# A change to a kernel

A Trainium2 kernel in raw Bass. Each change is traced through the code before it is run; then its result is given, and at the end why.

## The inputs

From the reference program:

~~~python
kernel_name = 'mk_seq_preln_d1_jaxref_r8_bb622b'
_drawn_inputs = setup_inputs
def setup_inputs(seed: int=0):
    np.random.seed(seed)
    _w = jnp.asarray
    def _L0_attn_setup():
        import jax, jax.numpy as jnp
        import numpy as np
        B, S, D, H = (4, 256, 128, 16)
        HD = D // H
        LN_EPS = 1e-05
        KERN_EPS = 1e-06
        def kernel_func(q, k):
            scores = jnp.einsum('bhqd,bhkd->bhqk', q, k) / jnp.sqrt(jnp.asarray(HD, q.dtype))
            w = jax.nn.relu(scores)
            return w / (jnp.sum(w, axis=-1, keepdims=True) + KERN_EPS)
        key = jax.random.key(seed)
        k1, k2, k3 = jax.random.split(key, 3)
        scale = 1.0 / np.sqrt(D)
        return {'x': jax.random.normal(k1, (B, S, D), dtype=jnp.float32), 'w_qkv': jax.random.normal(k2, (D, 3 * D), dtype=jnp.float32) * scale, 'w_out': jax.random.normal(k3, (D, D), dtype=jnp.float32) * scale, 'b_out': jnp.zeros((D,), dtype=jnp.float32), 'gamma': jnp.ones((D,), dtype=jnp.float32), 'beta': jnp.zeros((D,), dtype=jnp.float32)}
    _L0_attn_in = _L0_attn_setup()
    def _L0_ffn_setup():
        import jax, jax.numpy as jnp
        import numpy as np
        INPUT_SIZE = 128
        OUTPUT_SIZE = 128
        key = jax.random.key(seed)
        kx, kt, kp, ktn, kpn = jax.random.split(key, 5)
        x = jax.random.normal(kx, (8, 256, INPUT_SIZE), dtype=jnp.float32)
        theta = jax.random.normal(kt, (INPUT_SIZE, OUTPUT_SIZE), dtype=jnp.float32) * 0.02
        phi = jax.random.normal(kp, (INPUT_SIZE, OUTPUT_SIZE), dtype=jnp.float32) * 0.02
        theta_noise = jax.random.normal(ktn, (INPUT_SIZE, OUTPUT_SIZE), dtype=jnp.float32) * 0.01
        phi_noise = jax.random.normal(kpn, (INPUT_SIZE, OUTPUT_SIZE), dtype=jnp.float32) * 0.01
        return {'x': x, 'theta': theta, 'phi': phi, 'theta_noise': theta_noise, 'phi_noise': phi_noise}
    _L0_ffn_in = _L0_ffn_setup()
    _d = {'L0_attn_x': _L0_attn_in['x'], 'L0_attn_w_qkv': _L0_attn_in['w_qkv'], 'L0_attn_w_out': _L0_attn_in['w_out'], 'L0_attn_b_out': _L0_attn_in['b_out'], 'L0_attn_gamma': _L0_attn_in['gamma'], 'L0_attn_beta': _L0_attn_in['beta'], 'L0_ffn_theta': _L0_ffn_in['theta'], 'L0_ffn_phi': _L0_ffn_in['phi'], 'L0_ffn_theta_noise': _L0_ffn_in['theta_noise'], 'L0_ffn_phi_noise': _L0_ffn_in['phi_noise']}
    _x0 = _d['L0_attn_x']
    _d['L0_attn_x'] = jax.random.normal(jax.random.fold_in(jax.random.key(seed), 1), (1, 2048, 128), dtype=_x0.dtype)
    del _x0
    return _d
def setup_inputs(seed=0):
    import zlib
    import numpy as np
    out = dict(_drawn_inputs(seed))
    spreads = {'L0_attn_b_out': (0.0, 0.1), 'L0_attn_gamma': (1.0, 0.2), 'L0_attn_beta': (0.0, 0.1)}
    factors = {'L0_ffn_theta': 8.0, 'L0_ffn_theta_noise': 8.0}
    for name, (base, spread) in spreads.items():
        noise = np.random.default_rng([zlib.crc32(name.encode()), seed]).standard_normal(out[name].shape)
        drawn = base * np.exp(spread * noise) if base else spread * noise
        out[name] = jnp.asarray(drawn.astype(out[name].dtype))
    for name, factor in factors.items():
        out[name] = (out[name] * factor).astype(out[name].dtype)
    return out
~~~

## The kernel

This version passes the check below. Parts that the changes do not touch are left out, as marked.

~~~python
import math
from contextlib import ExitStack
import concourse.bass as bass
from concourse import mybir
F32 = mybir.dt.float32
F32R = mybir.dt.float32r
ALU = mybir.AluOpType
ACT = mybir.ActivationFunctionType
P = 128
S, D, H = 2048, 128, 16
HD = D // H
NT = S // P
TPC = 4
NC = NT // TPC
CW = TPC * P
G = 4
HPG = H // G
VW = 32
STEPS = G * NT
W_STEPS = 4
WARM_UP = 9
PSUM_PAIRS = 3
LAG = 2
FIRST_BOTH_LATE = ((4, 11, 13, 15), (3, 8, 10, 12, 14), (3, 5, 8, 10), (5, 8, 11, 13))
DVE_BOTH_LATE = ((), (), (12,), (3,))
BOTH_LATE = ((3, 7, 11, 13, 15), (3, 5, 7, 9, 11, 15), (3, 7, 11, 15), (3, 7, 11, 15))
LN_EPS = 1e-5
DEN_EPS = 1e-6 * math.sqrt(HD)
TWO_PI = 2 * math.pi
ROUND = 1.5 * 2.0**23
TWO_PI_PARTS = (6.28125, 0.0019340515136718750, TWO_PI - 6.28125 - 0.0019340515136718750)
PI_BELOW = 3.1415925
NORM_SEQ = 2
POST_SEQ = 7
class Own:
    def __init__(self, engine, sem, base=0):
        self.engine, self.sem, self.base, self.n = engine, sem, base, 0
    def later(self, instruction):
        self.n += 1
        instruction.then_inc(self.sem, 1)
    def wait(self):
        self.engine.wait_ge(self.sem, self.base + self.n)
    def __call__(self, instruction):
        self.later(instruction)
        self.wait()
def block_kernel(nc, x, w_qkv, w_out, b_out, gamma, beta, theta, phi, theta_noise, phi_noise, out):
# ... lines 47 to 49 left out
    with ctx:
        def sb(name, shape, dt=F32):
            return ctx.enter_context(nc.sbuf_tensor(name, shape, dt))
        def sem(name):
            return ctx.enter_context(nc.semaphore(name))
# ... lines 55 to 61 left out
        k_head = sb("k_head", [P, CW], F32R)
        q_head = sb("q_head", [P, CW], F32R)
        low_rows = sb("low_rows", [P, 2])
# ... lines 65 to 72 left out
        k_rep = sb("k_rep", [P, G, S], F32R)
        q_rep = sb("q_rep", [P, G, CW], F32R)
# ... lines 75 to 82 left out
        pv_dram = nc.dram_tensor("pv_dram", [G, HPG, VW, CW], F32).ap()
        inverse_dram = nc.dram_tensor("inverse_dram", [H, CW], F32).ap()
# ... lines 85 to 110 left out
        eps_dram = nc.dram_tensor("eps_dram", [NT, P], F32).ap()
# ... lines 112 to 117 left out
        sc = [ctx.enter_context(nc.psum_tensor(f"sc{i}", [P, 2, CW], F32)) for i in range(PSUM_PAIRS)]
        pv = [ctx.enter_context(nc.psum_tensor(f"pv{i}", [P, CW], F32)) for i in range(2)]
# ... lines 120 to 125 left out
        w_rep_ready = sem("w_rep_ready")
# ... lines 127 to 134 left out
        rep_done = sem("rep_done")
        k_head_ready = sem("k_head_ready")
        q_head_ready = sem("q_head_ready")
        rep_ready = sem("rep_ready")
# ... lines 139 to 143 left out
        w3_ready = sem("w3_ready")
# ... lines 145 to 216 left out
        def k_turn(c):
            return (4, 1, 2, 3)[c]
        def chunk(c):
            return bass.ds(c * TPC, TPC)
        class Part:
            def __init__(self, j, half=None):
                self.j, self.half = j, half
                self.n = j if half is None else j + half
                self.lo, self.tiles = (0, TPC) if half is None else (2 * half, 2)
                self.own = (post_own[half or 0], POST_SEQ * (0 if half else j))
                if half is None:
                    self.o_bank = self.y_bank = pv[1]
                    self.x1_bank = pv[0]
                else:
                    self.pv_bank, self.o_bank = sc[half][:, 0, :], sc[half][:, 1, :]
                    self.y_bank = sc[2][:, half, :]
                    self.x1_bank = self.pv_bank
            def sl(self):
                return slice(self.lo, self.lo + self.tiles)
            def cols(self):
                return slice(self.lo * P, (self.lo + self.tiles) * P)
            def all(self):
                return range(self.lo, self.lo + self.tiles)
            def rows(self):
                return bass.ds(self.j * TPC + self.lo, self.tiles)
            def pieces(self):
                if self.half is None:
                    return [(2 * self.j + i, range(2 * i, 2 * i + 2), pv[1]) for i in range(2)]
                return [(2 * (self.j + self.half) + i, range(self.lo + i, self.lo + i + 1), bank)
                        for i, bank in enumerate((self.o_bank, self.y_bank))]
        def pair_bank(c, s, late):
            return (2 * (STEPS * c + s) + late) % PSUM_PAIRS
        def act_takes_both(c, s):
            return s % NT in (BOTH_LATE if c else FIRST_BOTH_LATE)[s // NT]
        def dve_takes_both(c, s):
            return c == 0 and s % NT in DVE_BOTH_LATE[s // NT]
        def row(v, d):
            return v[:, :].unsqueeze(1).to_broadcast([P, d, D])
        with nc.Block() as block:
            @block.sync
            def _(sp):
                def replicate_q(c, g):
                    for j in range(4):
                        src = q_lo if j % 2 else q_hi
                        sp.dma_start(
                            q_rep[j:P:4, g, :].bitcast(F32),
                            src[32 * g:32 * g + 32, bass.ds(c * CW, CW)].bitcast(F32),
                        ).then_inc(q_loaded[g], 16)
                def replicate_k(g, lo, n, done, parts=range(4)):
                    for j in parts:
                        src = k_lo if j // 2 else k_hi
                        sp.dma_start(
                            k_rep[j:P:4, g, lo:lo + n].bitcast(F32),
                            src[32 * g:32 * g + 32, lo:lo + n].bitcast(F32),
                        ).then_inc(done, 16)
                def store(part):
                    sp.wait_ge(x2_ready, part.n + 1 if part.half is None else part.j + 2 * part.half + 2)
                    sp.dma_start(out_v[:, part.rows(), :], x2[:, part.sl(), :]).then_inc(stored, 16)
                def save_values(c, g):
                    m = G * c + g
                    sp.wait_ge(pv_out, m + 1)
                    if g == 0 and c > 0:
                        sp.wait_ge(raw_loaded, 16 * c)
                        sp.wait_ge(sums_loaded, 16 * c)
                    sp.dma_start(pv_dram[g].rearrange("i v q -> (i v) q"), pv_sb[:, :]).then_inc(pv_saved, 16)
                def scale_values(c, groups):
# ... lines 283 to 294 left out
                    sp.dma_start(o_scale[0:HD * heads, :], inverse_dram[0:heads].unsqueeze(1).to_broadcast(
                        [heads, HD, CW])).then_inc(scale_loaded, 16)
                def next_queries(c, g):
                    if c == 0:
                        sp.wait_ge(q_lo_ready, c + 2)
                    for s in scores:
                        sp.wait_ge(s, STEPS * c + NT * (g + 1))
                    replicate_q(c + 1, g)
# ... lines 303 to 345 left out
            def _(pool):
# ... lines 347 to 354 left out
                def pad_v(g):
                    heads = slice(HPG * g, HPG * (g + 1))
                    nc.gpsimd.memset(v_sb[:, :, heads, HD + 1:VW], 0.0).then_inc(v_pad, 1)
                pad_v(0)
                def means(c):
                    return mv[:, chunk(c), 0:1].to_broadcast([P, TPC, D])
                def normalise_x(c):
                    pool.wait_ge(rstd_ready, c + 1)
                    nc.gpsimd.tensor_tensor(xn[:, chunk(c), :], x_sb[:, chunk(c), :],
                                            means(c), ALU.subtract).then_inc(centred, 1)
                    pool.wait_ge(centred, c + 1)
                    nc.gpsimd.tensor_tensor(xn[:, chunk(c), :], xn[:, chunk(c), :],
                                            rstd[:, chunk(c)].unsqueeze(2).to_broadcast([P, TPC, D]),
                                            ALU.mult).then_inc(xn_ready, 1)
                pool.wait_ge(q_lo_ready, 1)
                pool.wait_ge(var_ready, NC)
                for g in range(1, G):
                    pad_v(g)
                pool.wait_ge(rstd_ready, NC)
                nc.gpsimd.tensor_tensor(eps_std[:, :], var_eps[:, :], rstd[:, :], ALU.mult).then_inc(std_ready, 1)
                pool.wait_ge(std_ready, 1)
                nc.gpsimd.tensor_scalar(eps_std[:, :], eps_std[:, :], DEN_EPS, None,
                                        ALU.mult).then_inc(eps_std_ready, 1)
                pool.wait_ge(eps_std_ready, 1)
                pool.wait_ge(angles_ready, 1)
# ... lines 380 to 387 left out
                for c in range(NC):
                    if c < NC - 1:
                        nc.gpsimd.tensor_tensor(xn[:, chunk(c), :], xn[:, chunk(c), :], row(bout_b, TPC),
                                                ALU.add).then_inc(xb_ready, 1)
                    pool.wait_ge(x_centred, c + 1)
                    nc.gpsimd.tensor_tensor(x_sb[:, chunk(c), :], x_sb[:, chunk(c), :], row(beta_b, TPC),
                                            ALU.add).then_inc(xb_ready, 1)
                def scale_o(c, groups):
                    rows = slice(0, HPG * HD * groups)
                    pool.wait_ge(raw_loaded, 16 * (c + 1))
                    pool.wait_ge(scale_loaded, 16 * (c + 1))
                    if c > 0:
                        pool.wait_ge(proj_done, c)
                    nc.gpsimd.tensor_tensor(oT[rows, :], o_raw[rows, :], o_scale[rows, :],
                                            ALU.mult).then_inc(oT_ready if groups == G else oT_three, 1)
                def mean_again(part):
                    pool.wait_ge(x1_ready, part.n + 1)
                    nc.gpsimd.tensor_tensor(x2[:, part.sl(), :], x1[:, part.sl(), :],
                                            mv[:, part.rows(), 0:1].to_broadcast([P, part.tiles, D]),
                                            ALU.add).then_inc(mean_back, 1)
                def finish(part):
                    mean_again(part)
                    for n, tiles, _ in part.pieces():
                        sl = slice(tiles.start, tiles.stop)
                        pool.wait_ge(sq_ready, n + 1)
                        nc.gpsimd.tensor_tensor(mag[:, sl, :], sq[:, sl, 0, :], sq[:, sl, 1, :],
                                                ALU.add).then_inc(sum_ready, 1)
                    pool.wait_ge(mag_ready, 2 * part.n + 2)
                    pool.wait_ge(mean_back, part.n + 1)
                    nc.gpsimd.tensor_tensor(x2[:, :, :], x2[:, :, :], mag[:, :, :], ALU.add).then_inc(x2_ready, 1)
                def centred_tail():
                    last = chunk(NC - 1)
# ... lines 420 to 425 left out
                    nc.gpsimd.tensor_tensor(wout_tail[:, 1, :], wout_tail[:, 0, :], gamma_b[:, :],
                                            ALU.mult).then_inc(tail_ready, 1)
                    pool.wait_ge(bias_centred, 1)
                    nc.gpsimd.tensor_tensor(x_tail[:, 0, :, :], xn[:, last, :], row(bias_tail, TPC),
                                            ALU.add).then_inc(x_tail_centred, 1)
                    pool.wait_ge(x_tail_centred, 1)
                    nc.gpsimd.tensor_tensor(x_tail[:, 1, :, :], x_tail[:, 0, :, :], row(gamma_b, TPC),
                                            ALU.mult).then_inc(tail_ready, 1)
                nc.gpsimd.memset(eps_col[:, :], LN_EPS).then_inc(eps_ready, 1)
                scale_o(0, G)
# ... lines 436 to 448 left out
            def _(act):
                def root(c):
                    act.wait_ge(var_ready, c + 1)
                    nc.scalar.activation(rstd[:, chunk(c)], inv_var[:, chunk(c)], ACT.Sqrt).then_inc(rstd_ready, 1)
                def take_xT(c):
                    act.wait_ge(xT_done, c + 2)
                    nc.scalar.copy(xT[:, c * CW:(c + 1) * CW], xT_bank[c]).then_inc(xT_ready, 1)
                def take_k(c):
                    act.wait_ge(k_done, k_turn(c))
                    nc.scalar.copy(k_hi[:, c * CW:(c + 1) * CW], k_bank[c]).then_inc(k_hi_ready, 1)
                def take_q(c):
                    act.wait_ge(q_done, c + 1)
                    nc.scalar.copy(q_hi[:, c * CW:(c + 1) * CW], q_bank[c]).then_inc(q_hi_ready, 1)
                def take_v(c):
                    act.wait_ge(v_done, c + 1)
                    act.wait_ge(var_ready, c + 1)
                    nc.scalar.activation(v_sb[:, chunk(c), :, HD],
                                         inv_var[:, chunk(c)].unsqueeze(2).to_broadcast([P, TPC, H]), ACT.Sqrt)
                    for t in range(TPC):
                        n = c * TPC + t
                        last = nc.scalar.activation(v_sb[:, n, :, 0:HD],
                                                    v_bank[c][:, t * P:(t + 1) * P].rearrange("p (h d) -> p h d", h=H),
                                                    ACT.Copy, scale=inv_var[:, n:n + 1])
                    last.then_inc(v_ready, 1)
                def take_head(head, bank, n, ready):
                    act.wait_ge(rep_done, n + 1)
                    nc.scalar.copy(head[:, :], bank).then_inc(ready, 1)
                act.dma_start(x_sb[:, 2:TPC, :], x_v[:, 2:TPC, :]).then_inc(x_second, 16)
                act.wait_ge(ident_ready, 1)
                nc.scalar.activation(spare_act[:, :], ident[:, 0:1], ACT.Sqrt)
                for half in range(2):
                    act.wait_ge(xT_done, half + 1)
                    cols = slice(half * 2 * P, (half + 1) * 2 * P)
                    nc.scalar.copy(xT[:, cols], xT_bank[0][:, half, 0:2 * P]).then_inc(xT_ready, 1)
                take_xT(1)
                take_head(k_head, sc[1][:, 0, :], 0, k_head_ready)
                take_head(q_head, pv[0][:, :], 1, q_head_ready)
                take_v(0)
                def relu_step(c, s):
                    early, late = sc[pair_bank(c, s, 0)], sc[pair_bank(c, s, 1)]
                    act.wait_ge(scores[0], STEPS * c + s + 1)
                    none = dve_takes_both(c, s)
                    nc.scalar.activation(w_buf[:, s % W_STEPS, 0, :], early[:, 0, :],
                                         ACT.Relu).then_inc(relu[0], 2 if none else 1)
                    if none:
                        return
                    act.wait_ge(scores[1], STEPS * c + s + 1)
                    n = 2 if act_takes_both(c, s) else 1
                    nc.scalar.activation(w_buf[:, s % W_STEPS, 2:2 + n, :], late[:, 0:n, :],
                                         ACT.Relu).then_inc(relu[0], 1)
                def take_pv(m, bank):
                    act.wait_ge(pv_done, m + 1)
                    act.wait_ge(pv_saved, 16 * m)
                    nc.scalar.copy(pv_sb[:, :], bank[:, :]).then_inc(pv_out, 1)
                def trig():
                    act.wait_ge(angles_ready, 1)
                    nc.scalar.activation(ffn_w[:, :, :], angles[:, 0:2, :], ACT.Sin).then_inc(trig_done, 1)
                def sine_table():
                    act.wait_ge(angles_ready, 1)
                    nc.scalar.activation(spare_act[:, :], angles[:, 0, 0:1], ACT.Sin)
                def sqrt_table():
                    nc.scalar.activation(spare_act[:, :], rstd[:, 0:1], ACT.Sqrt)
                def take_oT(part):
                    last = slice((G - 1) * HPG * HD, P)
                    act.wait_ge(oT_done, part.half + 1)
                    nc.scalar.copy(oT[last, part.cols()],
                                   part.o_bank[last, 0:part.tiles * P]).then_inc(oT_ready, 1)
                def post_root(part):
                    act.wait_ge(iv_ready[0], part.n + 1)
                    nc.scalar.activation(rs_p[:, part.sl()], iv_p[:, 0, part.sl()], ACT.Sqrt).then_inc(rs_ready, 1)
                def take_x1T(part):
                    act.wait_ge(x1T_done, part.n + 1)
                    nc.scalar.copy(x1T[:, part.cols()], part.x1_bank[:, 0:part.tiles * P]).then_inc(x1T_ready, 1)
                def square(part, i):
                    n, tiles, bank = part.pieces()[i]
                    act.wait_ge(ffn_done, n + 1)
                    nc.scalar.activation(sq[:, tiles.start:tiles.stop, :, :].rearrange("p t c d -> p (t c d)"),
                                         bank[:, 0:len(tiles) * 2 * D], ACT.Square).then_inc(sq_ready, 1)
                def magnitude(part, i):
                    n, tiles, _ = part.pieces()[i]
                    if i == 0:
                        act.wait_ge(iv_ready[1], part.n + 1)
                    act.wait_ge(sum_ready, n + 1)
                    for t in tiles:
                        last = nc.scalar.activation(mag[:, t, :], mag[:, t, :], ACT.Sqrt, scale=iv_p[:, 1, t:t + 1])
                    last.then_inc(mag_ready, 1)
                def after_pass(j):
                    part = Part(j)
                    return [((1, 4), lambda: post_root(part)), ((1, 13), lambda: take_x1T(part)),
                            ((2, 5), lambda: square(part, 0)), ((2, 9), lambda: square(part, 1)),
                            ((2, 13), lambda: magnitude(part, 0)), ((3, 5), lambda: magnitude(part, 1))]
                def run_pass(c, hooks):
                    for g in range(G):
                        for k in range(NT):
                            relu_step(c, NT * g + k)
                            if k == 1 and not c == g == 0:
                                take_pv(G * c + g - 1, pv[(g + 1) % 2])
                            for at, hook in hooks:
                                if at == (g, k):
                                    hook()
# ... lines 549 to 561 left out
                for part in halves:
                    nc.scalar.copy(pv_sb[:, part.cols()], pv[1][:, part.cols()]).then_inc(pv_out, 1)
                def tail_root(part):
                    act.wait_ge(tail_var, part.half + 1)
                    nc.scalar.activation(std_p[:, part.sl()], mv_p[:, part.sl(), 1], ACT.Sqrt,
                                         bias=eps_col[:, :]).then_inc(tail_std, 1)
# ... lines 568 to 576 left out
            def _(dve):
# ... lines 578 to 585 left out
                rows(nc.vector.tensor_scalar_mul(low_rows[:, :], low_rows[:, :], -1.0))
                def statistics(c):
                    dve.wait_ge(x_loaded[c], 16)
                    for t in range(c * TPC, (c + 1) * TPC):
                        if t == 2:
                            dve.wait_ge(x_second, 16)
                        last = nc.vector.bn_stats(stats[:, t, :], x_sb[:, t, :])
                    last.then_inc(stats_own, 1)
                def variance(c):
                    dve.wait_ge(stats_own, c + 1)
                    for t in range(c * TPC, (c + 1) * TPC):
                        last = nc.vector.bn_aggr(mv[:, t, :], stats[:, t, :])
                    own(last)
                    own(nc.vector.tensor_scalar_add(var_eps[:, chunk(c)], mv[:, chunk(c), 1], LN_EPS))
                    nc.vector.reciprocal(inv_var[:, chunk(c)], var_eps[:, chunk(c)]).then_inc(var_ready, 1)
                def low_part(lo, hi, hi_ready, lo_ready, c, bank, turn):
                    cols = slice(c * CW, (c + 1) * CW)
                    dve.wait_ge(hi_ready, turn)
                    nc.vector.tensor_tensor(lo[:, cols], bank, hi[:, cols].bitcast(F32),
                                            ALU.subtract).then_inc(lo_ready, 1)
                def take_k(c):
                    low_part(k_lo, k_hi, k_hi_ready, k_lo_ready, c, k_bank[c], k_turn(c))
                def take_q(c):
                    low_part(q_lo, q_hi, q_hi_ready, q_lo_ready, c, q_bank[c], c + 1)
                def low_rows_of(out, head, bank, n, ready):
                    dve.wait_ge(ready, 1)
                    nc.vector.scalar_tensor_tensor(out=out, in0=head[:, :].bitcast(F32), scalar=low_rows[:, n:n + 1],
                                                   in1=bank, op0=ALU.mult, op1=ALU.add).then_inc(rep_ready, 1)
                def take_weights():
                    centred_w = sc[2][:, 1, 0:3 * D].rearrange("p (h c d) -> p c h d", h=H, c=3)
                    dve.wait_ge(w_centred, 1)
                    for n in (1, 0):
                        nc.vector.tensor_copy(w_rep[:, n, :].rearrange("p (h d j) -> p h d j", h=HPG, j=4),
                                              centred_w[:, n, 0:HPG].unsqueeze(3).to_broadcast([P, HPG, HD, 4])
                                              ).then_inc(w_rep_ready, 1)
                    nc.vector.tensor_copy(w3[:, :, :].rearrange("p c (h d) -> p c h d", h=H),
                                          centred_w).then_inc(w3_ready, 1)
                statistics(0)
                take_weights()
                statistics(1)
                variance(0)
                low_rows_of(k_rep[:, 0, 0:CW], k_head, sc[1][:, 0, :], 1, k_head_ready)
                low_rows_of(q_rep[:, 0, :], q_head, pv[0][:, :], 0, q_head_ready)
                variance(1)
                def relu_step(c, s):
                    early, late = sc[pair_bank(c, s, 0)], sc[pair_bank(c, s, 1)]
                    both = act_takes_both(c, s)
                    dve.wait_ge(scores[0], STEPS * c + s + 1)
                    nc.vector.tensor_scalar(w_buf[:, s % W_STEPS, 1, :], early[:, 1, :],
                                            0.0, None, ALU.max).then_inc(relu[1], 2 if both else 1)
                    if not both:
                        dve.wait_ge(scores[1], STEPS * c + s + 1)
                        n = 0 if dve_takes_both(c, s) else 1
                        nc.vector.tensor_scalar(w_buf[:, s % W_STEPS, 2 + n:4, :], late[:, n:2, :],
                                                0.0, None, ALU.max).then_inc(relu[1], 1)
                def normalise(half, bank, tiles):
                    own = Own(dve, norm_own, NORM_SEQ * half)
                    n = tiles.stop - tiles.start
# ... lines 644 to 651 left out
                    nc.vector.tensor_tensor(
                        o_sb[:, tiles, (G - 1) * HPG * HD:].rearrange("p t (i d) -> p t i d", i=HPG),
                        pvT[:, :, :, 0:HD], den[:, tiles, :].unsqueeze(3).to_broadcast([P, n, HPG, HD]),
                        ALU.mult).then_inc(normed, 1)
                def invert_sums(c, groups):
                    rows = slice(0, HPG * HD * groups)
                    own = Own(dve, inverse_own, c)
                    dve.wait_ge(sums_loaded, 16 * (c + 1))
                    if c > 0:
                        dve.wait_ge(inverse_saved, 16 * c)
                    dve.wait_ge(eps_loaded, 16 * NC)
                    own(nc.vector.tensor_tensor(sums[rows, :], sums[rows, :], eps_spread[rows, c, :], ALU.add))
                    nc.vector.reciprocal(inverse[rows, :], sums[rows, :]).then_inc(inverse_ready, 1)
                def trig_angles(own):
                    both = angles[:, 0:2, :]
                    def add_noise():
                        dve.wait_ge(angles_loaded, 64)
                        own(nc.vector.tensor_tensor(both, both, angles[:, 2:4, :], ALU.add))
                    def in_turns():
                        nc.vector.tensor_scalar(turns[:, 0, :], angles[:, 0, :], 1 / TWO_PI, 0.25, ALU.mult, ALU.add)
                        own(nc.vector.tensor_scalar(turns[:, 1, :], angles[:, 1, :], 1 / TWO_PI, None, ALU.mult))
                    def whole_turns():
                        own(nc.vector.tensor_scalar_add(turns[:, :, :], turns[:, :, :], ROUND))
                        own(nc.vector.tensor_scalar_add(turns[:, :, :], turns[:, :, :], -ROUND))
                    def subtract(part):
                        own(nc.vector.scalar_tensor_tensor(out=both, in0=turns[:, :, :], scalar=-part, in1=both,
                                                           op0=ALU.mult, op1=ALU.add))
                    def clamp():
                        own(nc.vector.tensor_scalar_add(angles[:, 0, :], angles[:, 0, :], math.pi / 2))
                        nc.vector.tensor_scalar(both, both, PI_BELOW, -PI_BELOW, ALU.min,
                                                ALU.max).then_inc(angles_ready, 1)
                    return [add_noise, in_turns, whole_turns,
                            *(lambda part=part: subtract(part) for part in TWO_PI_PARTS), clamp]
                def residual(part):
                    dve.wait_ge(proj_done, part.n + 1)
                    nc.vector.tensor_tensor(
                        y[:, part.sl(), :],
                        part.y_bank[:, 0:part.tiles * P].rearrange("p (t d) -> p t d", t=part.tiles),
                        xn[:, part.rows(), :], ALU.add).then_inc(y_ready, 1)
                    dve.wait_ge(y_ready, part.n + 1)
                def post_stats(part, src):
                    for t in part.all():
                        last = nc.vector.bn_stats(stats_p[:, t, :], src[:, t, :])
                    part.chain(last)
                def post_inverse(part, norm):
                    nc.vector.memset(spare[:, :], 0.0)
                    for t in part.all():
                        last = nc.vector.bn_aggr(mv_p[:, t, :], stats_p[:, t, :])
                    part.chain(last)
                    part.chain(nc.vector.tensor_scalar_add(iv_p[:, norm, part.sl()], mv_p[:, part.sl(), 1], LN_EPS))
                    nc.vector.reciprocal(iv_p[:, norm, part.sl()],
                                         iv_p[:, norm, part.sl()]).then_inc(iv_ready[norm], 1)
                def times_gamma(part):
                    for t in part.all():
                        last = nc.vector.scalar_tensor_tensor(out=y[:, t, :], in0=y[:, t, :], scalar=mv_p[:, t, 0:1],
                                                              in1=gamma_b[:, :], op0=ALU.subtract, op1=ALU.mult)
                    part.chain.later(last)
                def first_residual(part):
                    dve.wait_ge(rs_ready, part.n + 1)
                    part.chain.wait()
                    for t in part.all():
                        last = nc.vector.scalar_tensor_tensor(
                            out=x1[:, t, :], in0=y[:, t, :], scalar=rs_p[:, t:t + 1],
                            in1=x_sb[:, bass.ds(part.j * TPC + t, 1), :].rearrange("p o d -> p (o d)"),
                            op0=ALU.mult, op1=ALU.add)
                    last.then_inc(x1_ready, 1)
                    dve.wait_ge(x1_ready, part.n + 1)
                def centre_ffn_w():
                    dve.wait_ge(means_done, 1)
                    nc.vector.tensor_copy(eps_T[:, :], pv[0][0:NT, 2 * D:2 * D + P]).then_inc(eps_T_ready, 1)
                    both = ffn_w[:, :, :].rearrange("p c d -> p (c d)")
                    nc.vector.tensor_tensor(both, both, pv[0][:, 0:2 * D], ALU.subtract).then_inc(ffn_w_ready, 1)
                def start_chain(part):
                    part.chain = Own(dve, *part.own)
                    return part
                def after_pass(j):
                    part = start_chain(Part(j))
                    return [((0, 7), lambda: invert_sums(j, G)),
                            ((0, 13), lambda: residual(part)), ((0, 15), lambda: post_stats(part, y)),
                            ((1, 3), lambda: post_inverse(part, 0)), ((1, 5), lambda: times_gamma(part)),
                            ((1, 7), lambda: first_residual(part)), ((1, 9), lambda: post_stats(part, x1)),
                            ((1, 11), lambda: post_inverse(part, 1)),
                            ((3, 15), lambda: dve.wait_ge(x2_ready, part.n + 1))]
                def run_pass(c, hooks):
                    for g in range(G):
                        for k in range(NT):
                            relu_step(c, NT * g + k)
                            for at, hook in hooks:
                                if at == (g, k):
                                    hook()
                trig = Own(dve, trig_own)
                run_pass(0, [((0, 0), lambda: take_k(1)), ((0, 1), lambda: statistics(2)),
                             ((0, 2), lambda: variance(2)), ((0, 4), lambda: statistics(3)),
                             ((0, 8), lambda: variance(3)),
                             ((0, 3), lambda: take_k(2)), ((0, 5), lambda: take_k(3)),
                             ((0, 6), lambda: take_k(0)), ((0, 7), lambda: take_q(0)),
                             ((1, 8), lambda: take_q(1)), ((2, 8), lambda: take_q(2)),
                             ((3, 8), lambda: take_q(3)), ((3, 13), centre_ffn_w)]
                         + list(zip(((1, 10), (1, 12), (1, 14), (2, 3), (2, 5), (2, 7), (2, 10)),
                                    trig_angles(trig))))
                dve.wait_ge(xb_ready, 2 * NC - 1)
                dve.wait_ge(consts_loaded, 64)
                def tail_means():
                    own = Own(dve, means_own)
                    nc.vector.tensor_reduce(row_means[:, 0:1], wout_sb[:, :], mybir.AxisListType.X, ALU.add)
                    own(nc.vector.tensor_reduce(row_means[:, 1:2], bout_b[:, :], mybir.AxisListType.X, ALU.add))
                    nc.vector.tensor_scalar_mul(row_means[:, :], row_means[:, :], 1 / D).then_inc(means_ready, 1)
# ... lines 759 to 763 left out
                def tail_stats(part):
                    dve.wait_ge(proj_done, part.n + 1)
                    for n, t in enumerate(part.all()):
                        last = nc.vector.bn_stats(stats_p[:, t, :], part.y_bank[:, n * P:(n + 1) * P])
                    own[part.half](last)
                def tail_variance(part):
                    for t in part.all():
                        last = nc.vector.bn_aggr(mv_p[:, t, :], stats_p[:, t, :])
                    last.then_inc(tail_var, 1)
                def tail_inverse(part):
                    dve.wait_ge(tail_std, part.half + 1)
                    own[part.half].later(nc.vector.reciprocal(rs_p[:, part.sl()], std_p[:, part.sl()]))
                def tail_x1(part):
                    dve.wait_ge(scaled_done, part.half + 1)
                    own[part.half].wait()
                    for n, t in enumerate(part.all()):
                        last = nc.vector.scalar_tensor_tensor(
                            out=x1[:, t, :], in0=pv[part.half][:, n * P:(n + 1) * P], scalar=rs_p[:, t:t + 1],
                            in1=x_sb[:, bass.ds(part.j * TPC + t, 1), :].rearrange("p o d -> p (o d)"),
                            op0=ALU.mult, op1=ALU.add)
                    last.then_inc(x1_ready, 1)
                    dve.wait_ge(x1_ready, part.n + 1)
                def tail_sum(part, i):
                    n, (t,), _ = part.pieces()[i]
                    dve.wait_ge(sq_ready, n + 1)
                    nc.vector.tensor_tensor(mag[:, t, :], sq[:, t, 0, :], sq[:, t, 1, :],
                                            ALU.add).then_inc(sum_ready, 1)
                def tail_finish(part, i):
                    n, (t,), _ = part.pieces()[i]
                    if i == 0:
                        dve.wait_ge(mean_back, part.n + 1)
                    dve.wait_ge(mag_ready, n + 1)
                    nc.vector.tensor_tensor(x2[:, t, :], x2[:, t, :], mag[:, t, :], ALU.add).then_inc(x2_ready, 1)
                for part in halves:
                    normalise(part.half, part.pv_bank, part.sl())
# ... lines 799 to 813 left out
                        stage(part, 0)
                        stage(part, 1)
            @block.tensor
            def _(pe):
                def transpose_first():
                    for t in range(TPC):
                        if t % 2 == 0:
                            pe.wait_ge(x_second if t else x_loaded[0], 16)
                        last = nc.tensor.transpose(xT_bank[0][:, t // 2, t % 2 * P:(t % 2 + 1) * P], x_sb[:, t, :], ident[:, :])
                        if t % 2:
                            last.then_inc(xT_done, 1)
                def project_rep(n, bank):
                    pe.wait_ge(w_rep_ready, 2 - n)
                    nc.tensor.matmul(bank, w_rep[:, n, :], xT[:, 0:CW], start=True,
                                     stop=True).then_inc(rep_done, 1)
                def transpose_x(c):
                    pe.wait_ge(x_loaded[c], 16)
                    if c == 2:
                        pe.wait_ge(xT_ready, 3)
                    elif c == 3:
                        pe.wait_ge(k_hi_ready, k_turn(2))
                        pe.wait_ge(k_lo_ready, k_turn(2))
                    for t in range(TPC):
                        last = nc.tensor.transpose(xT_bank[c][:, t * P:(t + 1) * P], x_sb[:, c * TPC + t, :],
                                                   ident[:, :])
                    last.then_inc(xT_done, 1)
                def project_k(c):
                    pe.wait_ge(xT_ready, c + 2)
                    if c == 2:
                        pe.wait_ge(v_ready, 2)
                    elif c == 0:
                        pe.wait_ge(k_hi_ready, k_turn(3))
                        pe.wait_ge(k_lo_ready, k_turn(3))
                    nc.tensor.matmul(k_bank[c], w3[:, 1, :], xT[:, c * CW:(c + 1) * CW], start=True,
                                     stop=True).then_inc(k_done, 1)
                def project_q(c):
                    if c > 0:
                        pe.wait_ge(pv_out, c)
                    else:
                        pe.wait_ge(k_hi_ready, NC)
                        pe.wait_ge(k_lo_ready, NC)
                    nc.tensor.matmul(q_bank[c], w3[:, 0, :], xT[:, c * CW:(c + 1) * CW], start=True,
                                     stop=True).then_inc(q_done, 1)
                def project_v(c):
                    if c == 1:
                        pe.wait_ge(xT_ready, 4)
                    elif c == 2:
                        pe.wait_ge(q_hi_ready, 1)
                        pe.wait_ge(q_lo_ready, 1)
                    elif c == 3:
                        pe.wait_ge(v_ready, 3)
                    for t in range(TPC):
                        last = nc.tensor.matmul(v_bank[c][:, t * P:(t + 1) * P],
                                                xT[:, (c * TPC + t) * P:(c * TPC + t + 1) * P], w3[:, 2, :],
                                                start=True, stop=True)
                    last.then_inc(v_done, 1)
                def warm_up(n, bank):
                    for _ in range(n):
                        nc.tensor.matmul(bank[:, 0:P], ident[:, :], ident[:, :], start=True, stop=True)
                pe.wait_ge(ident_ready, 1)
                warm_up(WARM_UP, pv[0])
                transpose_first()
                pe.wait_ge(centring_ready, 1)
                pe.wait_ge(wqkv_loaded, 16)
                nc.tensor.matmul(sc[2][:, 1, 0:3 * D], x1T[:, 0:P], wqkv_sb[:, :], start=True,
                                 stop=True).then_inc(w_centred, 1)
                transpose_x(1)
                pe.wait_ge(xT_ready, 2)
                project_rep(1, sc[1][:, 0, :])
                project_rep(0, pv[0][:, :])
                pe.wait_ge(w3_ready, 1)
                project_v(0)
                def score_step(c, s):
                    g, k = divmod(s, NT)
                    first = c == 0
                    if k == 0:
                        if first and g == 0:
                            pe.wait_ge(rep_ready, 2)
                        else:
                            pe.wait_ge(q_loaded[g], 64 * (c + 1) - (64 if g == 0 else 0))
                    if first and g == 0 and k % TPC == 0 and k > 0:
                        pe.wait_ge(k0_loaded[k // TPC], 64)
                    if first and g > 0 and k == 0:
                        pe.wait_ge(k_loaded[g], 64)
                    for half in range(2):
                        buf = pair_bank(c, s, half)
                        pair = 2 * (STEPS * c + s) + half
                        if pair >= PSUM_PAIRS:
                            for r in relu:
                                pe.wait_ge(r, pair - PSUM_PAIRS + 1)
                        elif buf == 0:
                            pe.wait_ge(xT_ready, 2)
                        elif buf == 1:
                            pe.wait_ge(rep_ready, 1)
                        else:
                            pe.wait_ge(v_ready, 1)
                        for i in (2 * half, 2 * half + 1):
                            rows = slice(32 * i, 32 * i + 32)
                            last = nc.tensor.matmul(sc[buf][:, i % 2, :], k_rep[rows, g, k * P:(k + 1) * P],
                                                    q_rep[rows, g, :], start=True, stop=True)
                        last.then_inc(scores[half], 1)
                def value_step(c, s):
                    g, k = divmod(s, NT)
                    first = c == 0
                    bank = pv[g % 2]
                    for r in relu:
                        pe.wait_ge(r, 2 * (STEPS * c + s) + 2)
# ... lines 921 to 945 left out
                    if k == NT - 1:
                        last.then_inc(pv_done, 1)
                def transpose_tiles(bank, src, tiles, done):
                    for n, t in enumerate(tiles):
                        last = nc.tensor.transpose(bank[:, n * P:(n + 1) * P], src(t), ident[:, :])
                    last.then_inc(done, 1)
                def transpose_pv(half, bank, tiles):
                    pe.wait_ge(pv_out, G * NC + half)
                    transpose_tiles(bank, lambda t: pv_sb[:, t * P:(t + 1) * P], tiles, pvT_done)
                def transpose_o(part):
                    pe.wait_ge(o_zero, 1)
                    pe.wait_ge(normed, part.half + 1)
                    transpose_tiles(part.o_bank, lambda t: o_sb[:, t, :], part.all(), oT_done)
                def project_out(part):
                    pe.wait_ge(oT_ready, part.n + 1)
                    if part.half is None:
                        pe.wait_ge(pv_out, G * (part.j + 1))
                    else:
                        pe.wait_ge(oT_three, 1)
                    for n, t in enumerate(part.all()):
                        last = nc.tensor.matmul(part.y_bank[:, n * P:(n + 1) * P], oT[:, t * P:(t + 1) * P],
                                                wout_sb[:, :], start=True, stop=True)
                    last.then_inc(proj_done, 1)
                def transpose_x1(part):
                    pe.wait_ge(x1_ready, part.n + 1)
                    if part.half is None:
                        pe.wait_ge(pv_out, G * part.j + G + 1)
                    transpose_tiles(part.x1_bank, lambda t: x1[:, t, :], part.all(), x1T_done)
                def ffn_means():
                    pe.wait_ge(averager_ready, 1)
                    pe.wait_ge(trig_done, 1)
                    pe.wait_ge(q_hi_ready, NC)
                    pe.wait_ge(q_lo_ready, NC)
                    nc.tensor.matmul(pv[0][:, 0:2 * D], averager[:, :], ffn_w[:, :, :].rearrange("p c d -> p (c d)"),
                                     start=True, stop=True)
                    pe.wait_ge(eps_std_ready, 1)
                    nc.tensor.transpose(pv[0][0:NT, 2 * D:2 * D + P], eps_std[:, :],
                                        ident[:, :]).then_inc(means_done, 1)
# ... lines 984 to 995 left out
                def after_pass(j):
                    part = Part(j)
                    return [((0, 12), lambda: project_out(part)),
                            ((1, 11), lambda: transpose_x1(part)), ((2, 4), lambda: ffn(part, 0)),
                            ((2, 8), lambda: ffn(part, 1))]
                def run_pass(c, hooks):
                    for s in range(STEPS):
                        score_step(c, s)
                        if s < LAG and c > 0:
                            value_step(c - 1, STEPS - LAG + s)
                        if s == 0:
                            if c == 0:
                                project_k(1)
                            continue
                        g, k = divmod(s - 1, NT)
                        for at, hook in hooks:
                            if at == (g, k):
                                hook()
                        if s >= LAG:
                            value_step(c, s - LAG)
# ... lines 1016 to 1028 left out
                first, second = halves
                def tail_x(part, which, bank):
                    nc.tensor.matmul(bank[:, 0:part.tiles * P], ident[:, :],
                                     x_tail[:, which, part.sl(), :].rearrange("p t d -> p (t d)"),
                                     start=True, stop=False)
                def project_tail(part, which, bank, done):
                    if which == 0:
                        pe.wait_ge(oT_ready, part.n + 1)
                        pe.wait_ge(oT_three, 1)
                    for n, t in enumerate(part.all()):
                        last = nc.tensor.matmul(bank[:, n * P:(n + 1) * P], oT[:, t * P:(t + 1) * P],
                                                wout_tail[:, which, :], start=False, stop=n == part.tiles - 1)
                    last.then_inc(done, 1)
# ... lines 1042 to 1059 left out
_INS = ["x", "w_qkv", "w_out", "b_out", "gamma", "beta", "theta", "phi", "theta_noise", "phi_noise"]
def kernel(**inputs):
# ... lines 1062 to 1066 left out
    for name in _INS:
# ... lines 1068 to 1070 left out
        args.append(nc.dram_tensor(f"{name}_dram", a.shape, mybir.dt.from_np(a.dtype), kind="ExternalInput").ap())
    args.append(nc.dram_tensor("out_dram", (1, S, D), F32, kind="ExternalOutput").ap())
# ... lines 1073 to 1076 left out
~~~

## The check

Each version is built for the chip and then run in the instruction-level simulator with its race detector on. The run must end, and the outputs must be finite and agree with the reference within bounds. A version can fail by a data race, a semaphore race, a deadlock, NaN or inf, wrong values, a read of memory that it has not written, or a refusal by the build. The simulator fills memory that was never written with NaN and refuses most reads of bytes that still belong to an earlier tile.

## Change 1, to the kernel above

~~~diff
--- before.py
+++ after.py
@@ -18,7 +18,7 @@
 VW = 32
 STEPS = G * NT
 W_STEPS = 4
-WARM_UP = 9
+WARM_UP = 7
 PSUM_PAIRS = 3
 LAG = 2
 FIRST_BOTH_LATE = ((4, 11, 13, 15), (3, 8, 10, 12, 14), (3, 5, 8, 10), (5, 8, 11, 13))
@@ -470,9 +470,9 @@
                                                     v_bank[c][:, t * P:(t + 1) * P].rearrange("p (h d) -> p h d", h=H),
                                                     ACT.Copy, scale=inv_var[:, n:n + 1])
                     last.then_inc(v_ready, 1)
-                def take_head(head, bank, n, ready):
+                def take_head(head, bank, n, ready, cols):
                     act.wait_ge(rep_done, n + 1)
-                    nc.scalar.copy(head[:, :], bank).then_inc(ready, 1)
+                    nc.scalar.copy(head[:, cols], bank[:, cols]).then_inc(ready, 1)
                 act.dma_start(x_sb[:, 2:TPC, :], x_v[:, 2:TPC, :]).then_inc(x_second, 16)
                 act.wait_ge(ident_ready, 1)
                 nc.scalar.activation(spare_act[:, :], ident[:, 0:1], ACT.Sqrt)
@@ -481,8 +481,9 @@
                     cols = slice(half * 2 * P, (half + 1) * 2 * P)
                     nc.scalar.copy(xT[:, cols], xT_bank[0][:, half, 0:2 * P]).then_inc(xT_ready, 1)
                 take_xT(1)
-                take_head(k_head, sc[1][:, 0, :], 0, k_head_ready)
-                take_head(q_head, pv[0][:, :], 1, q_head_ready)
+                take_head(q_head, pv[0][:, :], 0, q_head_ready, slice(0, CW))
+                take_head(k_head, sc[2][:, 1, :], 1, k_head_ready, slice(0, P))
+                take_head(k_head, sc[2][:, 1, :], 1, k_head_ready, slice(P, CW))
                 take_v(0)
                 def relu_step(c, s):
                     early, late = sc[pair_bank(c, s, 0)], sc[pair_bank(c, s, 1)]
@@ -607,14 +608,14 @@
                     low_part(k_lo, k_hi, k_hi_ready, k_lo_ready, c, k_bank[c], k_turn(c))
                 def take_q(c):
                     low_part(q_lo, q_hi, q_hi_ready, q_lo_ready, c, q_bank[c], c + 1)
-                def low_rows_of(out, head, bank, n, ready):
-                    dve.wait_ge(ready, 1)
-                    nc.vector.scalar_tensor_tensor(out=out, in0=head[:, :].bitcast(F32), scalar=low_rows[:, n:n + 1],
-                                                   in1=bank, op0=ALU.mult, op1=ALU.add).then_inc(rep_ready, 1)
+                def low_rows_of(out, head, bank, n, ready, cols, turn=1):
+                    dve.wait_ge(ready, turn)
+                    nc.vector.scalar_tensor_tensor(out=out[:, cols], in0=head[:, cols].bitcast(F32),
+                                                   scalar=low_rows[:, n:n + 1], in1=bank[:, cols], op0=ALU.mult, op1=ALU.add).then_inc(rep_ready, 1)
                 def take_weights():
                     centred_w = sc[2][:, 1, 0:3 * D].rearrange("p (h c d) -> p c h d", h=H, c=3)
                     dve.wait_ge(w_centred, 1)
-                    for n in (1, 0):
+                    for n in range(2):
                         nc.vector.tensor_copy(w_rep[:, n, :].rearrange("p (h d j) -> p h d j", h=HPG, j=4),
                                               centred_w[:, n, 0:HPG].unsqueeze(3).to_broadcast([P, HPG, HD, 4])
                                               ).then_inc(w_rep_ready, 1)
@@ -624,9 +625,9 @@
                 take_weights()
                 statistics(1)
                 variance(0)
-                low_rows_of(k_rep[:, 0, 0:CW], k_head, sc[1][:, 0, :], 1, k_head_ready)
-                low_rows_of(q_rep[:, 0, :], q_head, pv[0][:, :], 0, q_head_ready)
-                variance(1)
+                low_rows_of(q_rep[:, 0, :], q_head, pv[0][:, :], 0, q_head_ready, slice(0, CW))
+                low_rows_of(k_rep[:, 0, 0:CW], k_head, sc[2][:, 1, :], 1, k_head_ready, slice(0, P))
+                low_rows_of(k_rep[:, 0, 0:CW], k_head, sc[2][:, 1, :], 1, k_head_ready, slice(P, CW), 2)
                 def relu_step(c, s):
                     early, late = sc[pair_bank(c, s, 0)], sc[pair_bank(c, s, 1)]
                     both = act_takes_both(c, s)
@@ -740,9 +741,9 @@
                                 if at == (g, k):
                                     hook()
                 trig = Own(dve, trig_own)
-                run_pass(0, [((0, 0), lambda: take_k(1)), ((0, 1), lambda: statistics(2)),
-                             ((0, 2), lambda: variance(2)), ((0, 4), lambda: statistics(3)),
-                             ((0, 8), lambda: variance(3)),
+                run_pass(0, [((0, 0), lambda: take_k(1)), ((0, 1), lambda: variance(1)),
+                             ((0, 2), lambda: statistics(2)), ((0, 4), lambda: variance(2)),
+                             ((0, 8), lambda: statistics(3)), ((0, 9), lambda: variance(3)),
                              ((0, 3), lambda: take_k(2)), ((0, 5), lambda: take_k(3)),
                              ((0, 6), lambda: take_k(0)), ((0, 7), lambda: take_q(0)),
                              ((1, 8), lambda: take_q(1)), ((2, 8), lambda: take_q(2)),
@@ -823,7 +824,7 @@
                         if t % 2:
                             last.then_inc(xT_done, 1)
                 def project_rep(n, bank):
-                    pe.wait_ge(w_rep_ready, 2 - n)
+                    pe.wait_ge(w_rep_ready, n + 1)
                     nc.tensor.matmul(bank, w_rep[:, n, :], xT[:, 0:CW], start=True,
                                      stop=True).then_inc(rep_done, 1)
                 def transpose_x(c):
@@ -879,8 +880,9 @@
                                  stop=True).then_inc(w_centred, 1)
                 transpose_x(1)
                 pe.wait_ge(xT_ready, 2)
-                project_rep(1, sc[1][:, 0, :])
                 project_rep(0, pv[0][:, :])
+                pe.wait_ge(w3_ready, 1)
+                project_rep(1, sc[2][:, 1, :])
                 pe.wait_ge(w3_ready, 1)
                 project_v(0)
                 def score_step(c, s):
@@ -891,6 +893,8 @@
                             pe.wait_ge(rep_ready, 2)
                         else:
                             pe.wait_ge(q_loaded[g], 64 * (c + 1) - (64 if g == 0 else 0))
+                    if first and g == 0 and k == 1:
+                        pe.wait_ge(rep_ready, 3)
                     if first and g == 0 and k % TPC == 0 and k > 0:
                         pe.wait_ge(k0_loaded[k // TPC], 64)
                     if first and g > 0 and k == 0:
@@ -903,9 +907,8 @@
                                 pe.wait_ge(r, pair - PSUM_PAIRS + 1)
                         elif buf == 0:
                             pe.wait_ge(xT_ready, 2)
-                        elif buf == 1:
-                            pe.wait_ge(rep_ready, 1)
-                        else:
+                        elif buf == 2:
+                            pe.wait_ge(rep_ready, 3)
                             pe.wait_ge(v_ready, 1)
                         for i in (2 * half, 2 * half + 1):
                             rows = slice(32 * i, 32 * i + 32)
~~~

### Trace

1. Hunks in order.
- `WARM_UP` 9 to 7: two fewer matmuls into `pv[0][:, 0:P]`.
- ACT `take_head` gains `cols`.
- ACT order: q head first (`rep_done` 1, `pv[0]`), then the k head from `sc[2][:, 1, :]` in columns 0:128 and 128:512, both on `rep_done` 2; `k_head_ready` now reaches 2.
- DVE `low_rows_of` gains `cols` and `turn`.
- `take_weights` writes `w_rep` in order 0, 1.
- DVE `low_rows_of` runs three times, so `rep_ready` reaches 3; `variance(1)` leaves the prologue.
- DVE hooks: `variance(1)` at (0,1), `statistics(2)` (0,2), `variance(2)` (0,4), `statistics(3)` (0,8), `variance(3)` (0,9).
- `project_rep` waits `w_rep_ready >= n + 1`.
- PE: q projection first, then `w3_ready`, then the k projection into `sc[2][:, 1, :]`.
- `score_step`: `rep_ready >= 3` at k == 1; the `buf == 1` wait is dropped; `buf == 2` waits on `rep_ready` 3 and `v_ready` 1.

2. Warm-up. Both counts only write `pv[0]`, which `project_rep(0, ...)` overwrites with `start=True`. No semaphore counts them.

3. Do the counts still pair? `w_rep_ready` 1 is the copy for n=0, 2 is n=1; the waits are `n + 1`, so 1 and 2. `rep_done` 1 is q, 2 is k; `take_head` waits `n + 1` with n=0 for q and n=1 for k. Each semaphore has one incrementing engine, and the pairing holds.

4. Does the k projection overwrite `centred_w` too early? `centred_w` is `sc[2][:, 1, 0:384]`, read by three DVE copies. The last carries `then_inc(w3_ready, 1)`. PE now runs `pe.wait_ge(w3_ready, 1)` before `project_rep(1, sc[2][:, 1, :])`. The two earlier copies are covered by `w_rep_ready >= 2` inside `project_rep`. Every read is behind a wait.

5. The bank itself. `sc[2]` is `[P, 2, CW]` fp32, so `sc[2][:, 1, :]` is 512 × 4 B = 2 KiB per partition: one bank, over all 128 partitions. Its accesses after the projection:
- A1: ACT `copy(k_head[:, 0:128], bank[:, 0:128])`, raises `k_head_ready` to 1.
- A2: ACT `copy(k_head[:, 128:512], bank[:, 128:512])`, raises it to 2.
- D1: DVE `scalar_tensor_tensor` with `in1=bank[:, 0:128]`, after `wait_ge(k_head_ready, 1)`.
- D2: DVE on columns 128:512, after `wait_ge(k_head_ready, 2)`.

6. Is D1 ordered against A2? A2's only wait is `act.wait_ge(rep_done, 2)`, already met for A1, so A2 follows A1 at once. D1's wait is `turn=1`, met when A1 completes. Its earlier DVE neighbours are `variance(0)` and the q `low_rows_of`, which waits on `q_head_ready` 1; that comes from an ACT copy issued before A1. No DVE wait before D1 depends on A2, and ACT waits on no `rep_ready`. So A2 and D1 are both released by the end of A1, and nothing orders them.

7. Do two reads of disjoint columns conflict? The Trainium skill, "PSUM — Partial Sum Buffer", states that any two of TensorE, ScalarE and VectorE on one bank and quadrant at once raise `PSUM_COLLISION`. It includes a ScalarE read against a VectorE read, and disjoint columns of the bank. A2 and D1 share the bank and all four quadrants. In the passing version one whole-bank ACT copy ended before `dve.wait_ge(ready, 1)` passed; the split removes that separation. This is an unordered bank conflict. D2 is behind A2 by `turn=2` and is clean.

8. SBUF side of the split. A1 writes `k_head[:, 0:128]` and D1 reads it after count 1; A2 writes 128:512 and D2 reads it after count 2. The ranges are disjoint and written before they are read. `out[:, cols]` on `k_rep[:, 0, 0:CW]` covers all 512 columns in two parts. Each DVE instruction has one PSUM tensor input, which is legal.

9. Score reads. `rep_ready` counts q (1), k 0:128 (2), k 128:512 (3), all from DVE. Step s=0 reads `q_rep[rows, 0, :]` and `k_rep[rows, 0, 0:128]` after `rep_ready >= 2`. Step s=1 reads columns 128:256 after `rep_ready >= 3`; s=2 and s=3 come after that wait. From k=4 on, `k0_loaded` guards, unchanged.

10. Score writes. `pair_bank(0, s, late)` gives s=0: 0, 1; s=1: 2, 0. Pair 2 writes both banks of `sc[2]` after `rep_ready >= 3`, which follows D2, which follows A2; D1 is count 2. That write is closed. Pair 1 into `sc[1]` lost `rep_ready >= 1`, whose purpose was the k head in `sc[1][:, 0, :]`, now moved; the `rep_ready >= 2` wait still precedes it. Whether `sc[1]` also holds `xT_bank[1]` or `v_bank[0]` is decided in lines left out. For `xT_bank[1]`, `take_xT(1)` precedes the q `take_head` on ACT.

11. `project_v(0)` follows the k projection with only `w3_ready`. The mapping of `v_bank[0]` is left out. In the passing version `sc[2][:, 1, :]` was free after `w3_ready`, and `buf == 2` waited on `v_ready`, so `v_bank[0]` is one of the two banks of `sc[2]`. Were it `[:, 1, :]`, the write would race A1; were it `[:, 0, :]`, there is no overlap. The verdict does not rest on this.

12. Delayed variance: a cycle? `variance(1)` waits on `stats_own >= 2`, met by `statistics(1)`. It now runs after DVE `relu_step(0, 1)`, which needs `scores` 2; that needs `v_ready` 1, hence `var_ready` 1 from `variance(0)`, which is still in the prologue. The `variance(c)` calls keep the order 0 to 3, each after its `statistics(c)`, so the `var_ready` and `own` counts hold. The ACT and PE hook positions of `take_v(1..3)` are left out. `variance(2)` moves from step 2 to step 4 and `variance(3)` from step 8 to step 9, so a cycle through `take_v` cannot be excluded from the printed lines.

13. Weighing. The overlap of A2 and D1 in `sc[2][:, 1, :]` is unordered on every schedule and lies in the prologue, before any step where a moved `variance` could stall. The possible hang of step 12 comes later and depends on omitted lines. A pass requires that the race detector not treat two reads of disjoint columns in one bank as a conflict, although the check lists PSUM bank conflicts. The forecast is a data race at the first k `low_rows_of`.

Verdict before the run: it fails with a data race (chance of passing: 27 in 100).

### Result

The version failed with a data race.

~~~text
PsumBankConflict: PSUM bank conflict (core 0): DVE READ(sc2) and the earlier Activation READ(sc2) both use PSUM bank 5, partitions 0-31, and nothing orders them: the earlier instruction is Activation instruction #8 and engine DVE is only synchronized with Activation instructions through #7.
Prior Instruction I-406 : ACT TensorCopy wait:S[rep_done]>=2 out=[dt.float32r@k_head_set+128:[[512, 128], [1, 384]]] in=[dt.float32@sc2_set+640:[[1024, 128], [1, 384]]]  update:S[k_head_ready]++1
Current Instruction I-1649 : DVE TensorScalarPtr wait:S[k_head_ready]>=1 out=[dt.float32r@k_rep_set:[[8192, 128], [1, 128]]] in=[dt.float32@k_head_set:[[512, 128], [1, 128]], dt.float32@low_rows_set+1:[[2, 128], [1, 1]], dt.float32@sc2_set+512:[[1024, 128], [1, 128]]] op0=AluOpType.mult reverse0=False op1=AluOpType.add reverse1=False apply_transpose=False is_tensor_scalar_addr=False is_scalar_tensor_tensor=True is_tensor_tensor_scan=False negate_second_output=False  update:S[rep_ready]++1
~~~

## Trying a fix

Steps 6 and 7 found this: I-406 (Activation #8) is A2, I-1649 is D1, and `k_head_ready` 1 covers only #7, A1. The repair makes A2 wait for D1 through `rep_ready` 2, so D1 still needs only the first 128 columns.

~~~diff
--- before.py
+++ after.py
@@ -484,4 +484,5 @@
                 take_head(q_head, pv[0][:, :], 0, q_head_ready, slice(0, CW))
                 take_head(k_head, sc[2][:, 1, :], 1, k_head_ready, slice(0, P))
+                act.wait_ge(rep_ready, 2)
                 take_head(k_head, sc[2][:, 1, :], 1, k_head_ready, slice(P, CW))
                 take_v(0)
~~~

The accesses to the bank now run A1, D1, A2, D2. D1 needs only A1 and carries `rep_ready` 2; the third increment follows A2 through `k_head_ready` 2, so the new wait adds no cycle and no miscount. The risks are likely in left-out lines: where ACT calls `take_v(1)` to `take_v(3)` against the delayed `variance` hooks, and which bank `v_bank[0]` names. Those weigh less than the closed conflict. Chance of passing: 83 in 100.

The patched version passed the check.

The run confirms that the added wait closes the reported conflict and that the order of the four accesses brings no hang in the simulator; the patched version was not run on a chip. The patch cures the fault and keeps the split. It gives up the overlap of A2 with D1, and `take_v(0)` now also follows D1. Waiting for `k_head_ready` 2 before D1 would also order the pair. The risks named in the forecast were guesses at left-out lines.

## Why change 1 failed

The deciding rule comes from the Trainium skill, "PSUM — Partial Sum Buffer": two engines on one bank and 32-partition quadrant at once collide, even read against read. Before the change, one whole-bank copy carried the increment that `dve.wait_ge(ready, 1)` waited for. A chip would be harmed too whenever the two reads overlap in time: that page gives status 1004 and mostly wrong data for colliding readers.

The trace in hindsight. Steps 6 and 7 decided it. One clause of step 13 is false: the check as printed does not list PSUM bank conflicts, and the simulator reported this one as a data race. Steps 10, 11 and 12 rested partly on left-out lines: the bank mappings and the hook positions of `take_v`. Step 11's placing of `v_bank[0]` in `sc[2]` was an inference that no printed line confirms. The patched version leaves the `buf == 1` wait out and keeps `project_v(0)` behind `w3_ready` and the delayed `variance` hooks, so in the simulator none of them races or hangs. The doubt in step 13 is settled: the detector counts two unordered reads by different engines in one bank and quadrant as a conflict, disjoint columns included.

To carry over. When a copy out of a PSUM bank is split into column pieces and a second engine is released after the first piece, check whether that engine also reads or writes the same bank and quadrant while the later pieces can still run; disjoint columns and read-only access do not make it safe.
